# A change to a kernel

A Trainium2 kernel in Tile. Each change is traced through the code before it is run; then its result is given, and at the end why.

## The inputs

The reference program's inputs, by name, type and shape:

~~~text
x: float32 [2708, 128]
adj: float32 [2708, 2708]
L0_gnn_W: float32 [128, 128]
L0_gnn_b: float32 [128]
L1_gnn_Wq: float32 [1024, 128]
L1_gnn_Wk: float32 [1024, 128]
L1_gnn_Wv: float32 [1024, 128]
L1_gnn_Wo: float32 [128, 1024]
L2_gnn_W_n: float32 [128, 128]
L2_gnn_b_n: float32 [128]
L2_gnn_W_c: float32 [128, 128]
L2_gnn_b_c: float32 [128]
L2_gnn_gamma: float32 [128]
L2_gnn_beta: float32 [128]
L3_gnn_weight: float32 [128, 128]
L3_gnn_bias: float32 [128]
L3_gnn_w1: float32 [128, 256]
L3_gnn_b1: float32 [128]
~~~

## The kernel

This version passes the check below. Parts that the changes do not touch are left out, as marked.

~~~python
from contextlib import ExitStack
import concourse.bass as bass
import concourse.tile as tile
from concourse import mybir
from concourse.masks import make_identity
from concourse._compat import with_exitstack
FP = mybir.dt.float32
AF = mybir.ActivationFunctionType
ALU = mybir.AluOpType
AX = mybir.AxisListType
PSUM = bass.MemoryType.PSUM
DRAM = bass.MemoryType.DRAM
P = 128
BK = 512
HEAD = 8
GRP = 4
SLOT = 32
KS = 16
ROOM = (16, 9, 8, 7, 7, 7, 6, 6, 6, 5, 5, 5, 5, 4, 4, 4, 4, 3, 3, 3, 2, 2)
I32 = mybir.dt.int32
U32 = mybir.dt.uint32
HF = mybir.dt.float16
Q_UP, K_UP, MOST = 2.0**13, 2.0**8, 2.0**15
MAX_ADJ = 37
MAX_LOGIT = 0.3
ALPHA = 0.3835537994
LOGIT = 1 / (ALPHA * Q_UP * K_UP)
POLY = (2.6071958561, 3.3987033779, 2.9538204677, 1.9332496968)
def _cuts(n, w):
    return [(s, min(w, n - s)) for s in range(0, n, w)]
@with_exitstack
def gnn4_kernel(
# ... lines 33 to 53 left out
):
    nc = tc.nc
    N, C = x.shape
    assert C == P
    HD = wq.shape[0]
    assert HD == C * HEAD
    KC = HD // P
    NG = C // GRP
    rows = _cuts(N, P)
    NT = len(rows)
    NF = N // P
    REM = N - NF * P
    cols = _cuts(N, BK)
    NC = len(cols)
    assert NC <= 6
    assert NT == len(ROOM)
    EPS = 1e-5
    const = ctx.enter_context(tc.tile_pool(name="const", bufs=1))
    keep = ctx.enter_context(tc.tile_pool(name="keep", bufs=1))
    dram = ctx.enter_context(tc.tile_pool(name="dram", bufs=1, space=DRAM))
    ident = const.tile([P, P], FP, name="ident")
    make_identity(nc, ident)
    ident_h = const.tile([P, P], HF, name="ident_h")
    nc.vector.tensor_copy(ident_h, ident)
    ones = const.tile([P, P], FP, name="ones")
    nc.gpsimd.memset(ones, 1.0)
    eps = const.tile([P, 1], FP, name="eps")
    nc.gpsimd.memset(eps, EPS)
    x_sb = keep.tile([P, NT, C], FP, name="x_sb")
    deg = keep.tile([P, NT], FP, name="deg")
    nc.gpsimd.memset(deg, 1.0)
    adjT = dram.tile([N, N], FP, name="adjT")
    REC = 2 * KS + 1
    rec = keep.tile([P, NT, REC], I32, name="rec")
# ... lines 88 to 92 left out
    srt = keep.tile([P, NT, REC], I32, name="srt")
# ... lines 94 to 96 left out
    list_d = dram.tile([N, REC], I32, name="list_d")
    full = keep.tile([P, 1], FP, name="full")
    amin = keep.tile([P, NT], FP, name="amin")
    nc.gpsimd.memset(amin, 0.0)
    ovf = keep.tile([1, 1], I32, name="ovf")
    few = keep.tile([P, 1], FP, name="few")
    def neighbours(t, sz, a):
        nc.vector.tensor_reduce(amin[:sz, t : t + 1], a[:sz], axis=AX.X, op=ALU.min)
        yield
        for i in range(0, KS, 8):
            v = nval[:sz, t, i : i + 8]
            nc.vector.max(v, a[:sz])
            yield
            nc.vector.max_index(nbr[:sz, t, i : i + 8].bitcast(U32), v, a[:sz])
            yield
            if i + 8 < KS:
                nc.vector.match_replace(a[:sz], v, a[:sz], 0.0)
                yield
    def load_rows(eng, dst, src):
        if NF:
            eng.dma_start(dst[:, :NF], src[: NF * P].rearrange("(t p) c -> p t c", p=P))
        if REM:
            eng.dma_start(dst[:REM, NF], src[NF * P :])
    def store_rows(eng, dst, src):
        if NF:
            eng.dma_start(dst[: NF * P].rearrange("(t p) c -> p t c", p=P), src[:, :NF])
        if REM:
            eng.dma_start(dst[NF * P :], src[:REM, NF])
    load_rows(nc.sync, x_sb, x)
    def row_of(pool, src, name):
        r = pool.tile([1, src.shape[0]], FP, name=name)
        nc.sync.dma_start(r, src.rearrange("(o c) -> o c", o=1))
        return r
    def column_of(pool, src, name):
        r = pool.tile([src.shape[0], 1], FP, name=name)
        nc.sync.dma_start(r, src.rearrange("(c o) -> c o", o=1))
        return r
    def transposed(pool, work, ps, src, name):
        r, c = src.shape
        nr, ncc = r // P, c // P
        nat = work.tile([P, nr, c], FP, name=f"{name}_nat", tag="w_nat")
        nc.sync.dma_start(nat, src.rearrange("(t p) c -> p t c", p=P))
        dst = pool.tile([P, ncc, r], FP, name=name)
        for j in range(ncc):
            for i0, iw in _cuts(nr, 4):
                pt = ps.tile([P, BK], FP, name="w_ps", tag="tr")
# ... lines 143 to 146 left out
                nc.vector.tensor_copy(dst[:, j, i0 * P : (i0 + iw) * P], pt[:, : iw * P])
        return dst
    def norm_relu(pool, ps, name):
        h = pool.tile([P, NT, C], FP, name=f"h_{name}")
        hT = pool.tile([C, N], FP, name=f"hT_{name}")
        mv = pool.tile([P, NT, 2], FP, name=f"mv_{name}")
        nc.gpsimd.memset(mv, 1.0)
        for t, (_, sz) in enumerate(rows):
            st = pool.tile([P, nc.vector.BN_STATS_DIM], FP, name="ln_st", tag="ln_st", bufs=3)
            nc.vector.bn_stats(st[:sz], x_sb[:sz, t])
            nc.vector.bn_aggr(mv[:sz, t], st[:sz])
        rstd = pool.tile([P, NT], FP, name=f"rstd_{name}")
# ... lines 159 to 166 left out
        for t0, tw in _cuts(NT, 4):
            pt = ps.tile([P, BK], FP, name="ln_ps", tag="tr")
# ... lines 169 to 175 left out
            nc.vector.tensor_copy(hT[:, s0 : s0 + w], pt[:, :w])
        return h, hT
    with ExitStack() as ph:
        lp = ph.enter_context(tc.tile_pool(name="l0", bufs=1))
        ap = ph.enter_context(tc.tile_pool(name="l0_adj", bufs=3))
        tp = ph.enter_context(tc.tile_pool(name="l0_adjT", bufs=3))
        ps = ph.enter_context(tc.tile_pool(name="l0_ps", bufs=4, space=PSUM))
        pm = ph.enter_context(tc.tile_pool(name="l0_pm", bufs=2, space=PSUM))
        w0_sb = lp.tile([C, C], FP, name="w0_sb")
        nc.sync.dma_start(w0_sb, w0)
        b0_sb = row_of(lp, b0, "b0_sb")
        for t, (r0, sz) in enumerate(rows):
            a = ap.tile([P, N], FP, name="a_nat")
            nc.sync.dma_start(a[:sz], adj[r0 : r0 + sz])
            nc.vector.reduce_sum(deg[:sz, t : t + 1], a[:sz], axis=AX.X)
            at = tp.tile([P, NT, P], FP, name="a_tr")
            for m0, mw in _cuts(NT, 4):
                pt = ps.tile([P, 4, P], FP, name="a_ps", tag="tr")
# ... lines 194 to 202 left out
                if whole < mw:
                    nc.scalar.copy(at[:REM, NF, :sz], pt[:REM, whole, :sz])
            store_rows(nc.gpsimd, adjT[:, r0 : r0 + sz], at[:, :, :sz])
        h, hT = norm_relu(lp, ps, "0")
        dinv = lp.tile([P, NT], FP, name="dinv")
# ... lines 208 to 210 left out
        fc = lp.tile([P, NT, C], FP, name="fc")
        for t, (r0, sz) in enumerate(rows):
            pf = pm.tile([P, C], FP, name="fc_ps", tag="mm")
            nc.tensor.matmul(pf[:sz], hT[:, r0 : r0 + sz], w0_sb, start=True, stop=False)
            nc.tensor.matmul(pf[:sz], ones[0:1, :sz], b0_sb, start=False, stop=True)
            nc.vector.tensor_scalar_mul(fc[:sz, t], pf[:sz], dinv[:sz, t : t + 1])
        for t, (r0, sz) in enumerate(rows):
            at = tp.tile([P, NT, P], FP, name="a_tr")
            load_rows(nc.sync, at[:, :, :sz], adjT[:, r0 : r0 + sz])
            po = pm.tile([P, C], FP, name="l0_o", tag="mm")
# ... lines 221 to 227 left out
    VW = HEAD + 1
    QKV = 3 * HEAD + 1
    q_at, k_at, v_at = (slice(i * HEAD, (i + 1) * HEAD) for i in range(3))
    qkv_c = dram.tile([P, N + 1, QKV], FP, name="qkv_c")
    o_c = dram.tile([P, N, HEAD], FP, name="o_c")
    KW = NF * P + P
    q_n = dram.tile([N, C, HEAD], FP, name="q_n")
    kv_n = dram.tile([N, C, 2 * HEAD], FP, name="kv_n")
    more_n = dram.tile([N, C, VW], FP, name="more_n")
    o_g = dram.tile([NG, P, GRP * NT * VW], FP, name="o_g")
    def runs(d, t0, n=P):
        sh, r = d * N % P, d * N // P + t0
        if sh + n <= P:
            return [(0, n, sh, r)]
        return [(0, P - sh, sh, r), (P - sh, n, 0, r + 1)]
    def from_heads(eng, dst, src, d, t0, nt, n=P):
        for p0, p1, c, r in runs(d, t0, n):
            eng.dma_start(dst[p0:p1], src[c : c + p1 - p0, r : r + nt])
    def to_heads(eng, dst, src, d, t0, nt, n=P):
        for p0, p1, c, r in runs(d, t0, n):
            eng.dma_start(dst[c : c + p1 - p0, r : r + nt], src[p0:p1])
    top = keep.tile([P, 4], FP, name="top")
    most2 = keep.tile([P, 2, C], FP, name="most2")
    x1_d = dram.tile([N, C], FP, name="x1_d")
    store_rows(nc.sync, x1_d, x_sb)
    with ExitStack() as ph:
        lp = ph.enter_context(tc.tile_pool(name="l1p", bufs=1))
        wk_pool = ph.enter_context(tc.tile_pool(name="l1w", bufs=2))
        op = ph.enter_context(tc.tile_pool(name="l1o", bufs=2))
        ps = ph.enter_context(tc.tile_pool(name="l1p_ps", bufs=2, space=PSUM))
        pm = ph.enter_context(tc.tile_pool(name="l1p_pm", bufs=6, space=PSUM))
        def by_head(src, name):
            nat = wk_pool.tile([P, KC, C], FP, name=f"{name}_nat", tag="w_nat")
            nc.sync.dma_start(nat, src.rearrange("(t p) c -> p t c", p=P))
            dst = lp.tile([P, HEAD, C], FP, name=name)
            for i0, iw in _cuts(KC, 4):
                pt = ps.tile([P, BK], FP, name="w_ps", tag="tr")
# ... lines 265 to 270 left out
                )
            return dst
        wT = [
            by_head(w, f"wT{i}")
# ... lines 275 to 277 left out
        zero = lp.tile([P, QKV], FP, name="zero")
        nc.gpsimd.memset(zero, 0.0)
        nc.sync.dma_start(qkv_c[:, N], zero)
        for c0, cw in cols:
            ot = op.tile([P, BK, QKV], FP, name="qkv")
            nc.gpsimd.memset(ot[:, :, 3 * HEAD :], 1.0)
            for i in range(3):
                for e in range(HEAD):
                    pq = pm.tile([P, BK], FP, name="qkv_ps", tag="mm")
                    nc.tensor.matmul(
                        pq[:, :cw], wT[i][:, e], hT[:, c0 : c0 + cw], start=True, stop=True
                    )
                    scale = (ALPHA * C**-0.5 * Q_UP, K_UP, 1.0)[i]
# ... lines 291 to 296 left out
    def load_wo(lp, wk_pool, ps, tag):
        wo_nat = wk_pool.tile([P, HD], FP, name="wo_nat", tag=tag)
        nc.sync.dma_start(wo_nat, wo)
        wo_h = wo_nat.rearrange("p (c k) -> p k c", k=HEAD)
        woT = lp.tile([P, HEAD, C], FP, name="woT")
        for k0, kw in _cuts(HEAD, 4):
            pt = ps.tile([P, 4, C], FP, name="wo_ps", tag="tr")
            for k in range(kw):
                nc.tensor.transpose(pt[:, k], wo_h[:, k0 + k], ident)
            nc.vector.tensor_copy(woT[:, k0 : k0 + kw], pt[:, :kw])
        return woT
    def project_out(op, ps, woT, t):
        r0, sz = rows[t]
        o = op.tile([P, P, HEAD], FP, name="o_cr", tag="tmp")
# ... lines 311 to 314 left out
        po = ps.tile([P, C], FP, name="l1_o", tag="tr")
# ... lines 316 to 321 left out
    NB = -(-N // BK)
    BW = -(-N // NB // 2) * 2
    blocks = [min(b * BW, N - BW) for b in range(NB)]
    assert N % 2 == 0
    CH = 3
    with ExitStack() as ph:
        lp = ph.enter_context(tc.tile_pool(name="l1_c", bufs=1))
        knp = ph.enter_context(tc.tile_pool(name="l1_kn", bufs=1))
        kp = ph.enter_context(tc.tile_pool(name="l1_k", bufs=2))
        lg = ph.enter_context(tc.tile_pool(name="l1_lg", bufs=4))
        big = ph.enter_context(tc.tile_pool(name="l1_big", bufs=3))
        tm = ph.enter_context(tc.tile_pool(name="l1_tm", bufs=2))
        sm = ph.enter_context(tc.tile_pool(name="l1_sm", bufs=2))
        ps_l = ph.enter_context(tc.tile_pool(name="l1_psl", bufs=2, space=PSUM))
        ps_o = ph.enter_context(tc.tile_pool(name="l1_pso", bufs=1, space=PSUM))
        ps_t = ph.enter_context(tc.tile_pool(name="l1_pst", bufs=1, space=PSUM))
        LAG = 6
        cw = lp.tile([P, NT, KS], FP, name="c_w")
        HT = 12
        def split(raw, his, los):
            four = knp.tile([P, HT, GRP, 4, HEAD], HF, name="four", tag="four")[:, : raw.shape[2]]
            f = [four[:, :, :, e].rearrange("p t i k -> p i t k") for e in range(4)]
            for e in his:
                nc.vector.tensor_copy(f[e], raw)
            for e in los:
                nc.gpsimd.tensor_tensor(f[e], raw, f[his[0]], ALU.subtract)
            return four
        def prepare(g, got):
            raw = kp.tile([P, GRP, NT, QKV], FP, name="raw")
            rest = kp.tile([P, GRP, SLOT], FP, name="v_rest")
            nc.gpsimd.memset(rest, 0.0)
            for i in range(GRP):
                d = g * GRP + i
                from_heads(nc.sync, raw[:, i], qkv_c, d, 0, NT)
            if REM:
                for i in range(GRP):
                    for p0, p1, c, r in runs(g * GRP + i, NF, REM):
                        o = SLOT * i
                        nc.sync.dma_start(
                            rest[o + p0 : o + p1, i : i + 1, :VW],
                            qkv_c[c : c + p1 - p0, r : r + 1, 2 * HEAD :],
                        )
            yield
            yield
            kT = kp.tile([P, KW], HF, name="kT")
            qT = kp.tile([P, N], HF, name="qT")
            got.append((kT, qT, raw, rest))
            for e, at in enumerate((q_at, k_at)):
                sq = knp.tile([P, GRP, NT, HEAD], FP, name="sq", tag="four")
                nc.gpsimd.tensor_tensor(sq, raw[:, :, :, at], raw[:, :, :, at], ALU.mult)
                n2 = sm.tile([P, GRP, NT], FP, name="n2")
                yield
                nc.vector.reduce_sum(n2, sq, axis=AX.X)
                nc.vector.tensor_reduce(
                    most2[:, e, g * GRP : (g + 1) * GRP], n2, axis=AX.X, op=ALU.max
                )
                yield
            nc.gpsimd.memset(kT[:, NF * P :], 0.0)
            for at, his, los, dst in ((k_at, (0, 1), (2, 3), kT), (q_at, (0, 2), (1, 3), qT)):
                for m0, mw in _cuts(NT, 4):
                    if m0 % HT == 0:
                        four = split(raw[:, :, m0 : min(NT, m0 + HT), at], his, los)
                        yield
                        yield
                    pt = ps_t.tile([P, BK], HF, name="f_ps", tag="tr")
                    for m in range(mw):
                        mz = rows[m0 + m][1]
                        nc.tensor.transpose(
                            pt[:, m * P : m * P + mz],
                            four[:mz, m0 % HT + m].rearrange("p i e k -> p (i e k)"),
                            ident_h[:mz, :mz],
                        )
                    w = min(NF - m0, mw) * P
                    if dst is qT:
                        w = min(N - m0 * P, mw * P)
                    nc.vector.tensor_copy(dst[:, m0 * P : m0 * P + w], pt[:, :w])
                    if dst is kT and w < mw * P:
                        for i in range(GRP):
                            b = slice(SLOT * i, SLOT * (i + 1))
                            o = NF * P + SLOT * i
                            nc.vector.tensor_copy(kT[b, o : o + REM], pt[b, w : w + REM])
                    yield
        def sums(g, oT):
            ro = lp.tile([P, NT, GRP, VW], FP, name="o_raw")
            for m0, mw in _cuts(NT, 4):
                pt = ps_t.tile([P, 4, GRP, SLOT], FP, name="o_ps", tag="tr")
                for m in range(mw):
# ... lines 409 to 411 left out
                    )
                w = min(NF - m0, mw)
                nc.vector.tensor_copy(ro[:, m0 : m0 + w], pt[:, :w, :, :VW])
                if w < mw:
                    nc.vector.tensor_copy(ro[:REM, NF], pt[:REM, w, :, :VW])
                yield
            flat = ro.rearrange("p t i k -> p (t i k)")
            w = NF * GRP * VW
            nc.sync.dma_start(o_g[g, :, :w], flat[:, :w])
            if REM:
                nc.sync.dma_start(o_g[g, :REM, w:], flat[:REM, w:])
            yield
        def by_node(g):
            raw = big.tile([P, GRP, NT, QKV], FP, name="n_raw", tag="big")
# ... lines 426 to 428 left out
            kv = lp.tile([P, NT, GRP, 2, HEAD], FP, name="n_kv", tag="n_kv")
            qn = lp.tile([P, NT, GRP, HEAD], FP, name="n_q")
# ... lines 431 to 448 left out
        def search(t):
            r0, sz = rows[t]
            a = big.tile([P, N], FP, name="an", tag="big")
            nc.sync.dma_start(a[:sz], adj[r0 : r0 + sz])
            yield "loaded"
            yield from neighbours(t, sz, a)
        def ahead(gens):
            gens = list(gens)
            next(gens[0])
            yield
            for a, b in zip(gens, gens[1:] + [None]):
                for n, _ in enumerate(a):
                    yield
                    if n == 0 and b is not None:
                        next(b)
                        yield
        def in_order():
            B = KS + 1
            cnt = sm.tile([P, NT], FP, name="s_cnt")
            on = lp.tile([P, NT, KS], FP, name="s_on", tag="r_on")
            nc.vector.tensor_scalar(on, nval, 0.0, None, ALU.is_gt)
            nc.vector.reduce_sum(cnt, on, axis=AX.X)
            ki = tm.tile([P, B, NT], I32, name="s_ki", tag="tmp")
            nc.gpsimd.iota(ki, pattern=[[-1, B], [0, NT]], base=KS, channel_multiplier=0)
            ui = tm.tile([P, P], I32, name="s_ui", tag="c_q")
            nc.gpsimd.iota(ui, pattern=[[1, P]], base=0, channel_multiplier=-1)
            yield
            up = tm.tile([P, P], FP, name="s_up", tag="c_q")
            nc.vector.tensor_copy(up, ui)
            nc.vector.tensor_scalar(up, up, 0.0, None, ALU.is_gt)
            is_in = tm.tile([P, B, NT], FP, name="s_in", tag="tmp")
# ... lines 480 to 485 left out
            W = B * NT
            pt = ps_t.tile([P, BK], FP, name="s_tot", tag="tr")
            nc.tensor.matmul(pt[:, :W], ones, flat_in, start=True, stop=True)
            acc = [big.tile([P, W], FP, name=f"s_acc{i}", tag="big") for i in range(2)]
            nc.vector.memset(acc[0][:, :1], 0.0)
            nc.vector.tensor_copy(acc[0][:, 1:], pt[:, : W - 1])
            pt = ps_t.tile([P, BK], FP, name="s_pre", tag="tr")
            nc.tensor.matmul(pt[:, :W], up, flat_in, start=True, stop=True)
            pre = big.tile([P, W], FP, name="s_before", tag="big")
            nc.vector.tensor_copy(pre, pt[:, :W])
            yield
            a, b = acc
            w = 1
            while w < W:
                nc.vector.tensor_copy(b[:, :w], a[:, :w])
                nc.vector.tensor_tensor(b[:, w:], a[:, w:], a[:, : W - w], ALU.add)
# ... lines 502 to 506 left out
            place = sm.tile([P, NT], FP, name="s_place")
# ... lines 508 to 510 left out
            at = sm.tile([P, NT], I32, name="s_at")
# ... lines 512 to 525 left out
            over = lp.tile([P, NT, KS], FP, name="s_over", tag="r_on")
# ... lines 527 to 535 left out
        S = 2
        def from_neighbours():
# ... lines 538 to 540 left out
            nc.vector.tensor_scalar_add(cw, cw, -1.0)
            todo = [(t, s0, w) for t in range(NT) for s0, w in _cuts(ROOM[t], S)]
            qs, kvs, cs, accs = {}, {}, {}, {}
            done = []
            def load(b):
                t, s0, w = todo[b]
                r0, sz = rows[t]
                if s0 == 0:
                    qs[t] = tm.tile([P, C, HEAD], FP, name="c_q", tag="c_q")
# ... lines 550 to 555 left out
                kvs[b] = big.tile([P, S, C, 2, HEAD], FP, name="c_kv", tag="big")
# ... lines 557 to 565 left out
            def logits(b):
                t, s0, w = todo[b]
                sz = rows[t][1]
                cs[b] = sm.tile([P, S, C], FP, name="c_c")
                for e in range(w):
                    z = tm.tile([P, C, HEAD], FP, name="c_z", tag="tmp")
                    nc.vector.tensor_tensor(
                        z[:sz], kvs[b][:sz, e, :, 0], qs[t][:sz], ALU.mult
                    )
                    yield
                    nc.vector.reduce_sum(cs[b][:sz, e], z[:sz], axis=AX.X)
                    yield
            def values(b):
                t, s0, w = todo[b]
                r0, sz = rows[t]
                c, kv = cs.pop(b), kvs.pop(b)
                if s0 == 0:
                    accs[t] = lp.tile([P, C, VW], FP, name="c_acc", tag="n_kv")
# ... lines 584 to 590 left out
                for e in range(w):
                    first = s0 + e == 0
                    z = acc[:, :, :HEAD]
                    if not first:
                        z = tm.tile([P, C, HEAD], FP, name="c_z", tag="tmp")
# ... lines 596 to 612 left out
                if s0 + w == ROOM[t]:
                    done.append(t)
            def store():
                while done:
                    t = done.pop()
                    sz = rows[t][1]
                    nc.gpsimd.indirect_dma_start(
                        out=more_n.rearrange("n c k -> n (c k)"),
                        out_offset=bass.IndirectOffsetOnAxis(ap=s_row[:sz, t], axis=0),
                        in_=accs.pop(t)[:sz].rearrange("p c k -> p (c k)"),
                        in_offset=None,
                    )
            load(0)
            yield
            for b in range(len(todo) + 1):
                if b + 1 < len(todo):
                    load(b + 1)
                    yield
                if b < len(todo):
                    yield from logits(b)
                store()
                if b:
                    yield from values(b - 1)
                if b < len(todo):
                    t, _, w = todo[b]
                    sz = rows[t][1]
                    nc.scalar.activation(cs[b][:sz, :w], cs[b][:sz, :w], AF.Exp, scale=LOGIT)
# ... lines 640 to 642 left out
        def normalise(g):
            w = GRP * VW
            ro = tm.tile([P, NT, GRP, VW], FP, name="r_raw", tag="tmp")
            co = tm.tile([P, NT, GRP, VW], FP, name="r_more", tag="c_q")
            flat = ro.rearrange("p t i k -> p (t i k)")
            nc.sync.dma_start(flat[:, : NF * w], o_g[g, :, : NF * w])
            if REM:
                nc.sync.dma_start(flat[:REM, NF * w :], o_g[g, :REM, NF * w :])
            hs = slice(g * GRP, (g + 1) * GRP)
            load_rows(
# ... lines 653 to 659 left out
            rs = sm.tile([P, NT, GRP], FP, name="r_rs")
            on = lp.tile([P, GRP, NT, HEAD], FP, name="r_on")
            for t0, nt, sz in ((0, NF, P), (NF, 1, REM)):
                if not (nt and sz):
                    continue
                ts = slice(t0, t0 + nt)
# ... lines 666 to 677 left out
        def by_turns(a, b):
            gens = [a, b]
            while gens:
                for gen in list(gens):
                    try:
                        next(gen)
                        yield
                    except StopIteration:
                        gens.remove(gen)
        first = by_turns(
            ahead(search(t) for t in range(NT)), ahead(by_node(g) for g in range(NG))
# ... lines 689 to 691 left out
        for t, (r0, sz) in enumerate(rows):
            need = min((((r0 + sz) * P - 1) // N) // GRP, NG - 1)
            while done <= need:
                beside.append((normalise(done), done))
                done += 1
            beside.append((project_out(tm, ps_t, woT, t), need))
        def step(gens, summed):
            while gens and gens[0][1] < summed:
                try:
                    next(gens[0][0])
                    return True
                except StopIteration:
                    gens.pop(0)
        def run(gen):
            for _ in gen:
                pass
        last_t = NF if REM else NF - 1
        waiting = []
        def times_values(at_least):
            while len(waiting) > at_least:
                g, b, t, _, _ = waiting[0]
                n = GRP if t < NF else 1
                if len(waiting) < n + at_least:
                    return
                if t == 0:
                    accs.append(ps_o.tile([P, BK], FP, name="acc"))
                acc = accs[-1]
                _, _, raw, rest = got[g]
                flat = raw.rearrange("p i t k -> p (i t k)")
                for _ in range(n):
                    _, _, _, i, p = waiting.pop(0)
                    for j in [i] if t < NF else range(GRP):
                        o = (j * NT + t) * QKV + 2 * HEAD
                        nc.tensor.matmul(
                            acc[SLOT * j : SLOT * (j + 1), :BW],
                            flat[:, o : o + SLOT] if t < NF else rest[:, j],
                            p,
                            start=t == 0,
                            stop=t == last_t,
                        )
                if t == last_t:
                    if b == 0:
                        oTs.append(kp.tile([P, N], FP, name="oT", bufs=1))
                    nc.vector.tensor_copy(
                        oTs[g][:, blocks[b] : blocks[b] + BW], acc[:, :BW]
                    )
                    if b == NB - 1:
                        soon.insert(0, (sums(g, oTs[g]), -1))
        def logits_of(g, b, t, i, out):
            kT, qT = got[g][:2]
            r = slice(SLOT * i, SLOT * (i + 1)) if t < NF else slice(0, P)
            nc.tensor.matmul(
                out,
                kT[r, t * P : (t + 1) * P],
                qT[r, blocks[b] : blocks[b] + BW],
                start=True,
                stop=True,
            )
        class Polynomial:
            def __init__(self, g, b, t):
                self.at = g, b, t
                self.todo = set(range(GRP))
                xt = big.tile([P, 2, GRP, BW], FP, name="xt", tag="big")
                self.x, self.p = xt[:, 0], xt[:, 1]
                self.steps = self.evaluate()
            def take(self, busy):
                free = self.todo - busy
                if not free:
                    return
                i = max(free)
                self.todo.remove(i)
                pt = ps_t.tile([P, BK], FP, name="x_ps", tag="tr")
                logits_of(*self.at, i, pt[:, :BW])
                nc.vector.tensor_scalar_mul(self.x[:, i], pt[:, :BW], 1 / (Q_UP * K_UP))
            def evaluate(self):
                x, p = (a.rearrange("p i n -> p (i n)") for a in (self.x, self.p))
                t = x
                for c in POLY[::-1]:
                    nc.vector.scalar_tensor_tensor(p, t, c, x, ALU.add, ALU.mult)
                    t = p
                    yield
                nc.gpsimd.tensor_scalar_add(p, p, 1.0)
                yield
            def step(self):
                return not self.todo and next(self.steps, "done") == "done"
            def finish(self):
                while self.todo:
                    self.take(set())
                while not self.step():
                    pass
        got, oTs, accs = [], [], []
        soon = []
        AWAY = ()
        away = {}
        plan = []
        def stream():
            for g in range(NG):
                for b in range(NB):
                    mine = away.pop((g, b), {})
                    plan[:] = [e for e in plan if e[:2] != (g, b)]
                    for t in range(NF):
                        if t in mine:
                            yield g, b, t, None, mine[t]
                            continue
                        for i in range(GRP):
                            yield g, b, t, i, None
                    if REM:
                        yield g, b, NF, 0, None
        with tc.manual_schedule():
            run(prepare(0, got))
            src = stream()
            live = None
            n = 0
            more = True
            while more:
                chunk = []
                while len(chunk) < CH:
                    it = next(src, None)
                    if it is None:
                        more = False
                        break
                    g, b, t, i, poly = it
                    if (b, t, i) == (0, 0, 0):
                        while len(got) <= g or (soon and g):
                            if not step(soon, 0):
                                break
                        if g + 1 < NG:
                            soon.append((prepare(g + 1, got), -1))
                    if (t, i) == (0, 0) and beside[0][1] >= 0:
                        nxt = (g, b + 1) if b + 1 < NB else (g + 1, 0)
                        if nxt[0] < NG:
                            away[nxt] = {}
                            plan += [(*nxt, a) for a in AWAY]
                    if i is None:
                        poly.finish()
                        if poly is live:
                            live = None
                        chunk.append((g, b, t, None, poly))
                        if sum(e[3] is not None for e in chunk) == 0:
                            waiting += [(g, b, t, e, poly.p[:, e]) for e in range(GRP)]
                            chunk.pop()
                        continue
                    chunk.append((g, b, t, i, None))
                    if sum(e[3] is not None for e in chunk) == CH:
                        break
                if not chunk:
                    break
                mine = [e for e in chunk if e[3] is not None]
                k = len(mine)
                s = ps_l.tile([P, CH, BK], FP, name="sT")
                p = lg.tile([P, CH, BW], FP, name="p")
                for e, (g, b, t, i, _) in enumerate(mine):
                    logits_of(g, b, t, i, s[:, e, :BW])
                if live is None and plan:
                    g, b, t = plan[0]
                    if len(got) > g:
                        plan.pop(0)
                        live = Polynomial(g, b, t)
                        away[g, b][t] = live
                busy = {e[3] for e in mine} if all(e[2] < NF for e in mine) else set(range(GRP))
                if live is not None and live.todo:
                    live.take(busy)
                elif live is not None and n % 4 and live.step():
                    live = None
                nc.scalar.activation(p[:, :k], s[:, :k, :BW], AF.Exp, scale=LOGIT)
                e = 0
                for g, b, t, i, poly in chunk:
                    if i is None:
                        waiting += [(g, b, t, j, poly.p[:, j]) for j in range(GRP)]
                    else:
                        waiting.append((g, b, t, i, p[:, e]))
                        e += 1
                times_values(LAG)
                g = mine[0][0]
                n += 1
                if n % 4 == 0:
                    if not step(soon, 0) and first is None:
                        step(beside, max(g - 1, 0))
                elif n % 4 == 2 and soon and len(soon) > 1:
                    step(soon, 0)
                elif first is not None:
                    if n % 4 == 2:
                        continue
                    try:
                        next(first)
                    except StopIteration:
                        first = None
                elif n % 4 != 2:
                    step(beside, max(g - 1, 0))
            times_values(0)
            while step(soon, 0):
                pass
            while step(beside, NG):
                pass
    with ExitStack() as ph:
        gp = ph.enter_context(tc.tile_pool(name="l1g", bufs=1))
        gw = ph.enter_context(tc.tile_pool(name="l1g_w", bufs=2))
        g_l = ph.enter_context(tc.tile_pool(name="l1g_l", bufs=1, space=PSUM))
        g_t = ph.enter_context(tc.tile_pool(name="l1g_t", bufs=1, space=PSUM))
        g_o = ph.enter_context(tc.tile_pool(name="l1g_o", bufs=1, space=PSUM))
        q_f = dram.tile([N, P, HEAD], FP, name="q_f")
        k_f = dram.tile([N, P, HEAD], FP, name="k_f")
        v_f = dram.tile([N, P, VW], FP, name="v_f")
        o_f = dram.tile([N, P, HEAD], FP, name="o_f")
        nc.vector.memset(top, 0.0)
        p2 = gp.tile([C, 2], FP, name="p2")
        for e in range(2):
            pt = g_t.tile([P, BK], FP, name="g_tr", tag="tr")
# ... lines 900 to 907 left out
        pt = g_t.tile([P, BK], FP, name="g_tr", tag="tr")
        nc.tensor.transpose(pt[:4, :P], top, ident)
        t4 = gp.tile([4, 1], FP, name="top4")
        nc.vector.tensor_reduce(t4, pt[:4, :P], axis=AX.X, op=ALU.max)
        pt = g_t.tile([P, BK], FP, name="g_tr", tag="tr")
        nc.tensor.transpose(pt[:1, :4], t4, ident[:4, :4])
        bnd = gp.tile([1, 6], FP, name="bound")
# ... lines 915 to 924 left out
        pt = g_t.tile([P, BK], FP, name="g_tr", tag="tr")
        nc.tensor.matmul(pt[:, :1], ones[0:1], bnd[:, 5:6], start=True, stop=True)
        nc.vector.tensor_copy(few, pt[:, :1])
        nc.vector.tensor_tensor(bnd[:, 4:5], bnd[:, 4:5], bnd[:, 5:6], ALU.mult)
        flag = gp.tile([1, 2], I32, name="flag")
# ... lines 930 to 935 left out
        with tc.For_i(0, once):
            for r0, sz in rows:
                for at, dst in ((0, q_f), (HEAD, k_f), (2 * HEAD, v_f)):
                    b = gw.tile([P, P, dst.shape[2]], FP, name="bounce", tag="b")
# ... lines 940 to 943 left out
        def flat(src):
            return src.rearrange("r c h -> (r c) h")
        with tc.For_i(0, heads) as d:
            nat = []
            for src in (q_f, k_f, v_f):
                a = gp.tile([P, NT, src.shape[2]], FP, name=f"g_nat{len(nat)}")
                f = flat(src)[bass.ds(d * N, N)]
                load_rows(nc.sync, a, f)
                nat.append(a)
            q, k, v = nat
            kT = gp.tile([HEAD, N], FP, name="g_kT")
            for t, (r0, sz) in enumerate(rows):
                pt = g_t.tile([P, BK], FP, name="g_tr", tag="tr")
                nc.tensor.transpose(pt[:HEAD, :sz], k[:sz, t], ident[:sz, :sz])
                nc.vector.tensor_copy(kT[:, r0 : r0 + sz], pt[:HEAD, :sz])
            o = gp.tile([P, NT, HEAD], FP, name="g_o")
            for t, (r0, sz) in enumerate(rows):
                an = gw.tile([P, N], FP, name="g_adj")
                nc.sync.dma_start(an[:sz], adj[r0 : r0 + sz])
                pt = g_t.tile([P, BK], FP, name="g_tr", tag="tr")
                nc.tensor.transpose(pt[:HEAD, :sz], q[:sz, t], ident[:sz, :sz])
                qT = gw.tile([HEAD, P], FP, name="g_qT")
                nc.vector.tensor_copy(qT[:, :sz], pt[:HEAD, :sz])
                pl = g_l.tile([P, NC, BK], FP, name="g_l")
                for c, (c0, cw) in enumerate(cols):
                    nc.tensor.matmul(
                        pl[:sz, c, :cw], qT[:, :sz], kT[:, c0 : c0 + cw], start=True, stop=True
                    )
                    nc.vector.scalar_tensor_tensor(
# ... lines 973 to 979 left out
                mx = gw.tile([P, 1], FP, name="g_mx")
# ... lines 981 to 983 left out
                po = g_o.tile([P, VW], FP, name="g_acc")
                for m, (m0, mz) in enumerate(rows):
                    pt = g_t.tile([P, BK], FP, name="g_tr", tag="tr")
# ... lines 987 to 989 left out
                    pT = gw.tile([P, P], FP, name="g_pT")
# ... lines 991 to 994 left out
                rs = gw.tile([P, 1], FP, name="g_rs")
# ... lines 996 to 998 left out
        with tc.For_i(0, once):
            for r0, sz in rows:
                b = gw.tile([P, P, HEAD], FP, name="bounce", tag="b")
# ... lines 1002 to 1008 left out
    with ExitStack() as ph:
        lp = ph.enter_context(tc.tile_pool(name="l2", bufs=1))
        wk_pool = ph.enter_context(tc.tile_pool(name="l2w", bufs=2))
        ap = ph.enter_context(tc.tile_pool(name="l2_adj", bufs=4))
        ps = ph.enter_context(tc.tile_pool(name="l2_ps", bufs=2, space=PSUM))
# ... lines 1014 to 1021 left out
        di = lp.tile([P, NT], FP, name="di")
# ... lines 1023 to 1025 left out
        diB = lp.tile([P, N], FP, name="diB")
        for t, (r0, sz) in enumerate(rows):
            dg = lp.tile([P, P], FP, name="dg", tag="dg", bufs=2)
            nc.vector.tensor_scalar_mul(dg[:sz, :sz], ident[:sz, :sz], di[:sz, t : t + 1])
            pd = ps.tile([P, BK], FP, name="d_ps", tag="tr")
            nc.tensor.matmul(pd[:, :sz], ones[:sz], dg[:sz, :sz], start=True, stop=True)
            nc.scalar.copy(diB[:, r0 : r0 + sz], pd[:, :sz])
        ag = lp.tile([C, N], FP, name="ag")
        with tc.tile_pool(name="l2_pa", bufs=1, space=PSUM) as pa:
            pg = pa.tile([C, NC, BK], FP, name="pg")
            for t, (r0, sz) in enumerate(rows):
                a = ap.tile([P, N], FP, name="a2")
# ... lines 1038 to 1047 left out
        y = lp.tile([C, N], FP, name="y2")
        st = lp.tile([C, NC, nc.vector.BN_STATS_DIM], FP, name="bn_st")
        for c, (c0, cw) in enumerate(cols):
            py = ps.tile([P, BK], FP, name="y_ps", tag="tr")
            nc.tensor.matmul(
                py[:, :cw], wnT[:, 0], ag[:, c0 : c0 + cw], start=True, stop=False
            )
            nc.tensor.matmul(
                py[:, :cw], wcT[:, 0], hT[:, c0 : c0 + cw], start=False, stop=True
            )
            nc.scalar.activation(y[:, c0 : c0 + cw], py[:, :cw], AF.Identity, bias=bias)
            nc.vector.bn_stats(st[:, c], y[:, c0 : c0 + cw])
        mv = lp.tile([C, 2], FP, name="bn_mv")
        nc.vector.bn_aggr(mv, st.rearrange("p c k -> p (c k)"))
        rstd = lp.tile([C, 1], FP, name="bn_rstd")
        nc.scalar.activation(rstd, mv[:, 1:2], AF.Sqrt, bias=eps)
        nc.vector.reciprocal(rstd, rstd)
        for c, (c0, cw) in enumerate(cols):
# ... lines 1066 to 1068 left out
            for t, (r0, sz) in enumerate(rows):
                if c0 <= r0 < c0 + cw:
                    pt = ps.tile([P, BK], FP, name="y_tr", tag="tr")
                    nc.tensor.transpose(pt[:sz, :C], y[:, r0 : r0 + sz], ident)
                    nc.vector.tensor_tensor(x_sb[:sz, t], x_sb[:sz, t], pt[:sz, :C], ALU.add)
    gate_d = dram.tile([N + 1, 2 * C], FP, name="gate_d")
    own_d = dram.tile([N, 2 * C], FP, name="own_d")
    with ExitStack() as ph:
        lp = ph.enter_context(tc.tile_pool(name="l3", bufs=1))
        w3_sb = lp.tile([C, C], FP, name="w3_sb")
# ... lines 1079 to 1081 left out
        bn = lp.tile([P, NT, C], FP, name="bn")
        more = lp.tile([P, NT, C], FP, name="more")
        nc.gpsimd.memset(more, 0.0)
        with tc.tile_pool(name="l3w", bufs=1) as wk_pool, tc.tile_pool(
            name="l3_pw", bufs=4, space=PSUM
        ) as ps, tc.tile_pool(name="l3_tab", bufs=4) as tp:
            w1T = transposed(lp, wk_pool, ps, w1, "w1T")
            h, hT = norm_relu(lp, ps, "3")
            for t, (r0, sz) in enumerate(rows):
                pw = ps.tile([P, BK], FP, name="ab_ps", tag="tr")
                nc.tensor.matmul(
                    pw[:sz, : 2 * C],
                    hT[:, r0 : r0 + sz],
                    w1T.rearrange("p a c -> p (a c)"),
                    start=True,
                    stop=False,
                )
                nc.tensor.matmul(
                    pw[:sz, C : 2 * C], ones[0:1, :sz], b1_sb, start=False, stop=True
                )
                g = tp.tile([P, 2, C], FP, name="tab")
# ... lines 1103 to 1106 left out
            z = tp.tile([1, 2 * C], FP, name="tab_z")
            nc.vector.memset(z, 0.0)
            nc.sync.dma_start(gate_d[N : N + 1], z)
        def gated(pool, own, sz, idx, val, k):
            g = pool.tile([P, KS, 2 * C], FP, name="g")[:, :k]
# ... lines 1112 to 1118 left out
            z = pool.tile([P, KS, C], FP, name="z")[:, :k]
# ... lines 1120 to 1123 left out
            c = pool.tile([P, KS], FP, name="c")[:, :k]
# ... lines 1125 to 1128 left out
            )
            return z
        nc.vector.tensor_scalar_mul(s_val, s_val, few)
        with tc.tile_pool(name="l3_more", bufs=2) as mp, tc.tile_pool(
            name="l3_once", bufs=1
        ) as m1, tc.tile_pool(name="l3_mps", bufs=1, space=PSUM) as ps:
            revj = m1.tile([P, N], FP, name="revj")
            last = m1.tile([P, NT], FP, name="last")
            count = m1.tile([P, NT], FP, name="count")
# ... lines 1138 to 1140 left out
            with tc.For_i(0, nc.values_load(ovf, min_val=0, max_val=1)):
                ri = mp.tile([P, N], I32, name="key")
                nc.gpsimd.iota(ri, pattern=[[-1, N]], base=N, channel_multiplier=0)
                nc.vector.tensor_copy(revj, ri)
                for t, (r0, sz) in enumerate(rows):
                    key = mp.tile([P, N], FP, name="key")
# ... lines 1147 to 1149 left out
            most = mp.tile([P, 1], FP, name="most")
            nc.vector.tensor_reduce(most, count, axis=AX.X, op=ALU.max)
            pt = ps.tile([P, BK], FP, name="most_ps", tag="most_ps")
            nc.tensor.transpose(pt[:1, :P], most, ident)
            n_f = mp.tile([1, 1], FP, name="n_f")
            nc.vector.tensor_reduce(n_f, pt[:1, :P], axis=AX.X, op=ALU.max)
            nc.vector.tensor_scalar_add(n_f, n_f, 7.0)
            n_i = mp.tile([1, 1], I32, name="n_i")
# ... lines 1158 to 1160 left out
            with tc.For_i(0, rounds):
                for t, (r0, sz) in enumerate(rows):
                    key = mp.tile([P, N], FP, name="key")
# ... lines 1164 to 1170 left out
                    m = mp.tile([P, 8], FP, name="key_m")
                    nc.vector.max(m[:sz], key[:sz])
                    nc.vector.tensor_copy(last[:sz, t : t + 1], m[:sz, 7:8])
                    f = mp.tile([P, 8], FP, name="col_f")
                    idx = mp.tile([P, 8], I32, name="idx")
                    ent = mp.tile([P, 8], I32, name="ent")
                    val = mp.tile([P, 8], FP, name="val")
                    nc.vector.tensor_scalar(f[:sz], m[:sz], -1.0, float(N), ALU.mult, ALU.add)
                    nc.vector.tensor_copy(idx[:sz], f[:sz])
                    row = mp.tile([P, 1], I32, name="row_i")
                    nc.gpsimd.iota(row, pattern=[[0, 1]], base=r0, channel_multiplier=1)
                    base = mp.tile([P, 1], FP, name="row_f")
# ... lines 1183 to 1198 left out
                    e = mp.tile([P, C], FP, name="extra")
# ... lines 1200 to 1203 left out
            with tc.For_i(0, nc.values_load(ovf, min_val=0, max_val=1)):
                for t, (r0, sz) in enumerate(rows):
                    pt = ps.tile([P, BK], FP, name="more_ps", tag="most_ps")
                    nc.tensor.transpose(pt[:, :sz], more[:sz, t], ident[:sz, :sz])
                    mT = mp.tile([C, P], FP, name="more_T")
                    nc.vector.tensor_copy(mT[:, :sz], pt[:, :sz])
                    pt = ps.tile([P, BK], FP, name="more_ps", tag="most_ps")
                    nc.tensor.matmul(pt[:sz, :C], mT[:, :sz], w3_sb, start=True, stop=True)
                    nc.vector.tensor_tensor(x_sb[:sz, t], x_sb[:sz, t], pt[:sz, :C], ALU.add)
        store_rows(nc.sync, own_d[:, :C], bn)
        store_rows(nc.sync, own_d[:, C:], x_sb)
        gp = ph.enter_context(tc.tile_pool(name="l3_g", bufs=4))
        ready = []
        def scatter():
            t, ot = ready.pop(0)
            sz = rows[t][1]
            nc.gpsimd.indirect_dma_start(
                out=out,
                out_offset=bass.IndirectOffsetOnAxis(ap=s_row[:sz, t], axis=0),
                in_=ot[:sz],
                in_offset=None,
            )
        sm = ph.enter_context(tc.tile_pool(name="l3_sm", bufs=2))
        ps = ph.enter_context(tc.tile_pool(name="l3_ps", bufs=3, space=PSUM))
        pm = ph.enter_context(tc.tile_pool(name="l3_pm", bufs=3, space=PSUM))
        for t, (_, sz) in enumerate(rows):
            row = bass.IndirectOffsetOnAxis(ap=s_row[:sz, t], axis=0)
            own = gp.tile([P, 2 * C], FP, name="own")
# ... lines 1232 to 1236 left out
            pu = ps.tile([C, P], FP, name="sup_ps")
# ... lines 1238 to 1241 left out
            su = sm.tile([C, P], FP, name="sup")
            nc.scalar.copy(su[:, :sz], pu[:, :sz])
            po = pm.tile([P, C], FP, name="l3_o")
            nc.tensor.matmul(po[:sz], su[:, :sz], w3_sb, start=True, stop=False)
            nc.tensor.matmul(po[:sz], ones[0:1, :sz], b3_sb, start=False, stop=True)
            ot = gp.tile([P, C], FP, name="o3")
            nc.vector.tensor_tensor(ot[:sz], own[:sz, C:], po[:sz], ALU.add)
            ready.append((t, ot))
            if t >= 2:
                scatter()
        scatter()
        scatter()
_INS = [
# ... lines 1255 to 1258 left out
def kernel(**inputs):
# ... lines 1260 to 1263 left out
    from concourse.bass_utils import run_bass_kernel_spmd as _run
    nc = _bacc.Bacc("TRN2", target_bir_lowering=False, num_devices=1)
    arrays, args = {}, []
    for name in _INS:
        a = _np.ascontiguousarray(inputs[name])
        arrays[f"in_{name}_dram"] = a
        args.append(
            nc.dram_tensor(
# ... lines 1272 to 1274 left out
    args.append(
        nc.dram_tensor("out_0_dram", inputs["x"].shape, FP, kind="ExternalOutput").ap()
# ... lines 1277 to 1279 left out
    r = _run(nc, [arrays], core_ids=[0])
    return r.results[0]["out_0_dram"]
~~~

## The check

Each version is built for the chip and then run in the instruction-level simulator with its race detector on. The run must end, and the outputs must be finite and agree with the reference within bounds. A version can fail by a data race, a semaphore race, a deadlock, NaN or inf, wrong values, a read of memory that it has not written, or a refusal by the build. The simulator fills memory that was never written with NaN and refuses most reads of bytes that still belong to an earlier tile. Tile gives a tile its slot at its first write; tiles of one tag take their slots in the order in which the code first writes them, while other ready work may be reordered; a deadlock over slots is found when the kernel is built.

## Change 1, to the kernel above

~~~diff
--- before.py
+++ after.py
@@ -328,7 +328,7 @@
         lp = ph.enter_context(tc.tile_pool(name="l1_c", bufs=1))
         knp = ph.enter_context(tc.tile_pool(name="l1_kn", bufs=1))
         kp = ph.enter_context(tc.tile_pool(name="l1_k", bufs=2))
-        lg = ph.enter_context(tc.tile_pool(name="l1_lg", bufs=4))
+        lg = ph.enter_context(tc.tile_pool(name="l1_lg", bufs=6))
         big = ph.enter_context(tc.tile_pool(name="l1_big", bufs=3))
         tm = ph.enter_context(tc.tile_pool(name="l1_tm", bufs=2))
         sm = ph.enter_context(tc.tile_pool(name="l1_sm", bufs=2))
@@ -336,6 +336,7 @@
         ps_o = ph.enter_context(tc.tile_pool(name="l1_pso", bufs=1, space=PSUM))
         ps_t = ph.enter_context(tc.tile_pool(name="l1_pst", bufs=1, space=PSUM))
         LAG = 6
+        FIRST = 4
         cw = lp.tile([P, NT, KS], FP, name="c_w")
         HT = 12
         def split(raw, his, los):
@@ -707,12 +708,13 @@
                 pass
         last_t = NF if REM else NF - 1
         waiting = []
-        def times_values(at_least):
-            while len(waiting) > at_least:
+        def times_values(at_least, sets):
+            while len(waiting) > at_least and sets:
                 g, b, t, _, _ = waiting[0]
                 n = GRP if t < NF else 1
-                if len(waiting) < n + at_least:
+                if len(waiting) < n + at_least + FIRST * (t == 0 < at_least):
                     return
+                sets -= t < NF
                 if t == 0:
                     accs.append(ps_o.tile([P, BK], FP, name="acc"))
                 acc = accs[-1]
@@ -757,12 +759,13 @@
             def take(self, busy):
                 free = self.todo - busy
                 if not free:
-                    return
+                    return False
                 i = max(free)
                 self.todo.remove(i)
                 pt = ps_t.tile([P, BK], FP, name="x_ps", tag="tr")
                 logits_of(*self.at, i, pt[:, :BW])
                 nc.vector.tensor_scalar_mul(self.x[:, i], pt[:, :BW], 1 / (Q_UP * K_UP))
+                return True
             def evaluate(self):
                 x, p = (a.rearrange("p i n -> p (i n)") for a in (self.x, self.p))
                 t = x
@@ -781,7 +784,7 @@
                     pass
         got, oTs, accs = [], [], []
         soon = []
-        AWAY = ()
+        AWAY = (3, 13)
         away = {}
         plan = []
         def stream():
@@ -800,8 +803,9 @@
         with tc.manual_schedule():
             run(prepare(0, got))
             src = stream()
-            live = None
             n = 0
+            live = []
+            last_x = 0
             more = True
             while more:
                 chunk = []
@@ -824,8 +828,8 @@
                             plan += [(*nxt, a) for a in AWAY]
                     if i is None:
                         poly.finish()
-                        if poly is live:
-                            live = None
+                        if poly in live:
+                            live.remove(poly)
                         chunk.append((g, b, t, None, poly))
                         if sum(e[3] is not None for e in chunk) == 0:
                             waiting += [(g, b, t, e, poly.p[:, e]) for e in range(GRP)]
@@ -842,17 +846,15 @@
                 p = lg.tile([P, CH, BW], FP, name="p")
                 for e, (g, b, t, i, _) in enumerate(mine):
                     logits_of(g, b, t, i, s[:, e, :BW])
-                if live is None and plan:
-                    g, b, t = plan[0]
-                    if len(got) > g:
-                        plan.pop(0)
-                        live = Polynomial(g, b, t)
-                        away[g, b][t] = live
+                if plan and len(got) > plan[0][0] and (not live or not live[-1].todo):
+                    g, b, t = plan.pop(0)
+                    live.append(Polynomial(g, b, t))
+                    away[g, b][t] = live[-1]
                 busy = {e[3] for e in mine} if all(e[2] < NF for e in mine) else set(range(GRP))
-                if live is not None and live.todo:
-                    live.take(busy)
-                elif live is not None and n % 4 and live.step():
-                    live = None
+                if live and n >= last_x + 3 and live[-1].take(busy):
+                    last_x = n
+                if live and n % 2 and live[0].step():
+                    live.pop(0)
                 nc.scalar.activation(p[:, :k], s[:, :k, :BW], AF.Exp, scale=LOGIT)
                 e = 0
                 for g, b, t, i, poly in chunk:
@@ -861,7 +863,7 @@
                     else:
                         waiting.append((g, b, t, i, p[:, e]))
                         e += 1
-                times_values(LAG)
+                times_values(LAG, 1 + (len(waiting) > LAG + 9))
                 g = mine[0][0]
                 n += 1
                 if n % 4 == 0:
@@ -878,7 +880,7 @@
                         first = None
                 elif n % 4 != 2:
                     step(beside, max(g - 1, 0))
-            times_values(0)
+            times_values(0, len(waiting))
             while step(soon, 0):
                 pass
             while step(beside, NG):
~~~

### Trace

1. The diff, in order.
- `l1_lg` goes from 4 to 6 buffers (tile `p`, [128, 3, BW] fp32).
- `FIRST = 4` is new.
- `times_values` gains `sets`, a limit on value sets per call, and a larger threshold when the head has `t == 0`.
- `take` returns True or False.
- `AWAY` becomes `(3, 13)`, so the dormant `Polynomial` path runs: tag `big` (3 slots), tag `tr` in `ps_t` (one bank), DVE and GpSimd steps.
- `live` becomes a list, and `last_x` spaces the takes. The removal after `finish`, creation and stepping are adapted.
- The two calls of `times_values` pass a limit.

2. Sizes. `NT` is 22 from `len(ROOM)`, so N lies in 2689..2816, and the remainder must fit a 32-wide slot. N = 2708 serves as an example: NF = 21, REM = 20, NB = 6, BW = 452, blocks 0, 452, ..., 2256.

3. Space. `p` costs 3·452·4 = 5424 B, padded to 5440 B, so the growth is 10880 B. The printed tiles give roughly: const and keep 20 KB, `l1_c` 21, `four` 3, `l1_k` 2·20.4 + 10.8 = 51.5, `l1_lg` 32.5, `big` 3·16384 = 49.2, `l1_tm` 16.4, `l1_sm` about 5. That is near 199 KB against about 213 KB usable. Some tiles are in omitted lines, so the sum is not exact, but the margin is well above 5 KiB. PSUM stays at 6 + 1 + 1 = 8 banks. `xt` needs 2·4·452·4 = 14464 B, below the 16384 B of `c_kv`, so tag `big` does not grow.

4. Can `p` run out of its 6 slots? Each iteration adds at most 3 exp items. Away from a block start, a set leaves when `len(waiting)` reaches 10, so 6 to 9 items remain. At a block start the threshold is 4 + 6 + 4 = 14, so at most 13 remain. Worst alignment: tile m holds one `t == 0` item, and m+1..m+4 bring the total to 13. `exp` of tile m+5 then needs the slot of m-1. The items of m-1 precede the block's head and have left, because a `t = 20` set needs only 10 and the remainder item only 7. A two-item tile beside a polynomial still leaves 14 items in five tiles, and the polynomial's own four items raise the length and hasten the drain. Six slots cover it.

5. Does the limit starve the queue? A block yields 19·4 + 1 exp items plus 8 polynomial items, 85 in about 26 iterations, or 3.3 each; one set removes 4. At t = 3, four iterations leave 12 items. The polynomial and a chunk make 19, above 15, so two sets leave. `sets -= t < NF` leaves remainder items uncounted. In the final call every set subtracts one from a limit of `len(waiting)`, and `0 < at_least` is false, so the queue empties.

6. Are accumulation groups kept whole? `n = GRP` pops four entries. A polynomial appends its four together, either from an empty chunk or in chunk order after the exp items before it. Neither 3 nor 13 is 0 or the last t, so `start=t == 0` and `stop=t == last_t` are untouched. The four outputs at `SLOT * j` lie in different quadrants of one bank, which the Trainium skill's PSUM page makes separate zero regions.

7. How many `xt` tiles coexist with three `big` slots? At block b's start, (b,3) and (b,13) live. (b+1,3) takes the third slot. Its takes are at least three iterations apart: n0, +3, +6, +9. A three-item chunk leaves one free group, rotating 3, 2, 1, 0, and spacing 3 visits all four. The next object appears after `todo` empties and first writes `x` at about n0+12. (b,3) enters `waiting` at iteration 4 or 5, and its values are issued near 6 or 7. Its slot is therefore released by matmuls already issued. (b,13) is issued near 19, before the following block asks for a slot. Three suffice.

8. Could `c_kv`, `an` or `n_raw` hold `big` at the same time? Planning requires `beside[0][1] >= 0`. The initial `beside` list is omitted, but `step(beside, ...)` is called in the loop only once `first` is None, and the printed normalise and project entries are those with need ≥ 0. The printed part of `normalise` and `project_out` uses `tmp`, `c_q` and `tr`. The three-deep `c_kv` traffic thus appears to end first; the omitted list is the reservation.

9. Does a polynomial read `kT` or `qT` before a writer exists? `got.append` precedes the transposes, so `len(got) > plan[0][0]` alone does not protect. The plan for (g+1, 0) is made at the start of (g, 5), about 130 iterations after `prepare(g+1)` was queued. `prepare` yields 26 times: 2, then 4, then 10 for K and 10 for Q. The polynomial needs `kT` columns of t = 3 and 13, all written by step 16, and `qT[:, 0:452]`, written by about step 17. Even with seven `sums` steps first, taken at double rate, one step per four iterations gives about 28 by then. The writes come first in the code. For (g, b+1) the operands are complete.

10. The single `tr` bank. `take` issues `logits_of` and then its DVE evacuation in one call, as `prepare` and `sums` do within one step, so no holder straddles another in printed code. Lines 316 to 321 of `project_out` are hidden. Successive takes use different row tiles but have the evacuation between them, so the same-bank rule for row tiles is respected. `s[:, e]` occupies three other banks.

11. Could in-order queues cross? `prepare(g+2)` starts with a memset of `rest` and a load of `raw`, which wait for group g's last value matmuls, issued within a few iterations. The PE instructions before them are logits, takes, earlier value matmuls and those of `beside` steps. The take's DVE multiply needs only an already released `xt` slot. GpSimd's `+ 1.0` feeds later value matmuls only. `oT` has one buffer; `sums(g)` takes seven steps, finished before block (g+1, 0) ends.

12. Bookkeeping. `live[0]` steps on odd n and returns False while `todo` is non-empty. Six calls span 12 iterations, so (b+1,3) completes near n0+22 and (b+1,13) near n0+34, before use. A late one is completed by `finish`, then removed by `if poly in live`. `plan[:]` drops stale entries when a block's dict is popped. `take` on an empty `todo` returns False.

13. Values. With x = ALPHA·logit, Horner gives x⁵ + 1.9332x⁴ + 2.9538x³ + 3.3987x² + 2.6072x + 1. exp(2.6072x) has 2.6072, 3.3987, 2.9537, 1.925 and 1.004, so for logits up to `MAX_LOGIT` the difference is minute. Operands are fp32 SBUF with equal start partitions, and the in-place updates are elementwise. The output dtype matches `p` from `Exp`.

14. Weighing. No certain fault appears. The riskiest new access is the first `x` write of (b+1,13) into a `big` slot. It is closed by `n >= last_x + 3`, which puts it after the values of (b,3). Next is the cross-group `kT` read, closed by the step count in 9. The forecast is a pass, with a slot deadlock through hidden `beside` entries as the main residual risk.

Verdict before the run: it passes the check (chance of passing: 84 in 100).

### Result

The version passed the check. It also gave the right result on a Trainium2 chip.

## Why change 1 passed

A near version deadlocked:

~~~text
DeadlockException: Deadlock detected!
Tile p_2787 (needed by I-2791, InstActivation from kernel.py::858) is waiting for a slot of tag 'p' (without tag= or offset=, a tile's tag is its name) of pool 'l1_lg' (bufs=6); all of that tag's slots are held by p_2724, p_2732, p_2738, p_2752, p_2774, p_2781.
Tile sT_2801 (needed by I-2803, InstMatmult from kernel.py::745) is waiting for a slot of tag 'sT' (without tag= or offset=, a tile's tag is its name) of pool 'l1_psl' (bufs=2); all of that tag's slots are held by sT_2786, sT_2795.
[cut]
~~~

From that version to this one:

~~~diff
--- before.py
+++ after.py
@@ -713,5 +713,5 @@
                 g, b, t, _, _ = waiting[0]
                 n = GRP if t < NF else 1
-                if len(waiting) < n + at_least + (t == 0 and at_least) * FIRST:
+                if len(waiting) < n + at_least + FIRST * (t == 0 < at_least):
                     return
                 sets -= t < NF
~~~

The easiest break is the delay at a block start. While the head of `waiting` has `t == 0` and the queue is below the threshold, no value matmul is issued, so every newer `p` tile stays held. `FIRST * (t == 0 < at_least)` is `FIRST` times a truth value. With `at_least` = 6 the threshold is 4 + 6 + 4 = 14. One item in the head's tile and four full tiles make 13, so the call that adds the next tile's items reaches 14 within six slots, and that tile's `Exp` needs only the slot of the tile before the head's, whose matmuls are already issued.

The near version's `(t == 0 and at_least) * FIRST` yields 6, not True, so the threshold is 4 + 6 + 24 = 34. Six tiles hold at most 18 items; with one polynomial's four that is 22. The seventh `Exp` needs a slot that only unissued value matmuls can free. The message shows this: `p_2787` waits while six `p` tiles hold tag `p` with `bufs=6`. `sT_2801` waits too, likely because `sT_2786`, a holder, is read by the same blocked `Exp`.

The expression's values come from the code, the slot exhaustion from the message. For `t` other than 0, and for `at_least` = 0, both forms add nothing.

The trace in hindsight. Step 4 decided it: threshold 14 against six slots. Step 14 ranked an `xt` slot as riskiest, but the near version failed on `p`.

Step 4 is false in "so 6 to 9 items remain": after the polynomial at t = 3, step 5's own 19 items minus two sets leave 11. The slot argument survives.

Step 9 is false in "by about step 17": 16 calls finish K, two more yield after the Q split, and call 19 writes `qT[:, 0:452]`. About 28 calls still cover it.

Step 11 is false for the last group in "finished before block (g+1, 0) ends". No `prepare` is queued then, so `len(soon) > 1` fails and `sums` gets one step in four iterations; seven steps need about 28, more than a block of about 26. Only the first six steps read `oT`, and by this count they likely still precede its next write.

The pass settles the slot doubts of steps 3, 7 and 8 for this build. Steps 3, 8 and 10 leaned on left-out lines.

To carry over. When a change delays the consumers of a tile ring, evaluate the new threshold as a number, including what Python's `and` returns, and compare it with the items the ring's slots can hold.
